# A change to a kernel

A Trainium2 kernel in raw Bass. Each change is traced through the code before it is run; then its result is given, and at the end why.

## The inputs

The reference program's inputs, by name, type and shape:

~~~text
x: float32 [1250, 1024]
src: int32 [20000]
dst: int32 [20000]
L0_gnn_W: float32 [1024, 1024]
L0_gnn_b: float32 [1024]
L0_mix_Wq: float32 [1024, 1024]
L0_mix_bq: float32 [1024]
L0_mix_Wk: float32 [1024, 1024]
L0_mix_bk: float32 [1024]
L0_mix_Wv: float32 [1024, 1024]
L0_mix_bv: float32 [1024]
L0_mix_Wo: float32 [1024, 1024]
L0_mix_bo: float32 [1024]
L0_mix_P: float32 [16, 64, 64]
L0_ffn_Wg: float32 [8, 1024, 128]
L0_ffn_Wu: float32 [8, 1024, 128]
L0_ffn_Wd: float32 [8, 128, 1024]
L0_ffn_Wr: float32 [1024, 8]
L0_ffn_temperature: float32 [1]
~~~

## The kernel

This version passes the check below. Parts that the changes do not touch are left out, as marked.

~~~python
from contextlib import ExitStack
import concourse.bass as bass
import numpy as np
from concourse import mybir
F32 = mybir.dt.float32
F32R = mybir.dt.float32r
F16 = mybir.dt.float16
I32 = mybir.dt.int32
ALU = mybir.AluOpType
ACT = mybir.ActivationFunctionType
AX_X = mybir.AxisListType.X
RMAX = bass.bass_isa.ReduceOp.max
P = 128
N = 1250
D = 1024
NT = (N + P - 1) // P
NP = NT * P
KC = D // P
W = D // 2
BANK = 512
HD = 64
E_EDGES = 20000
NCH = (E_EDGES + 4 * P - 1) // (4 * P) * 4
NEXP = 8
# ... lines 25 to 31 left out
NWIN = NP // WIN
SRCG = NP // 4
# ... lines 34 to 56 left out
    for hf in range(2):
# ... lines 58 to 68 left out
    for hf in range(2):
# ... lines 70 to 76 left out
OXL = OX + 40960
OW0 = OXL + 40960
OW1 = OW0 + 32768
OH = OW1 + 32768
OS = OH + 40960
OC = OS + 21536
# ... lines 83 to 85 left out
def gps_layer(nc, x, src, dst, wk_nat, wq_nat, pbd, bk_col, bq_col, wv_pan, bv, wh_pan, bh, wo_t, bo,
              wgu_pan, wd_pan, wr_t, temp, out):
    ctx = ExitStack()
    with ctx:
        def at(name, shape, dt, off):
            return nc.alloc_sbuf_tensor_at(name, shape, dt, offset=off)
        def sem(name):
            return ctx.enter_context(nc.semaphore(name))
# ... lines 94 to 104 left out
        m_d = dram("m_d", [2, 2, P, KC, W])
        c_d = dram("c_d", [NT, P, NP])
        x1_d = dram("x1_d", [NT, P, D])
        fb_d = dram("fb_d", [1, D])
        wx_d = dram("wx_d", [NEXP, NP])
        (ident, wr, wrs, zlog, wexp, dis, vscale, tmp_t, flag, degi, lnw, stats0, bqf, ones8) = lay_out((
            ("ident", [P, P], F32), ("wr", [P, KC * NEXP], F32), ("wrs", [P, KC, 2 * NEXP], F32R),
            ("zlog", [P, NT * NEXP], F32), ("wexp", [P, NT * NEXP], F32), ("dis", [P, NT], F32),
            ("vscale", [P, NT], F32), ("tmp_t", [P, 2], F32), ("flag", [P, 1], I32), ("degi", [P, 2], F32),
            ("lnw", [P, 2, 20], F32), ("stats0", [P, NT, 12], F32), ("bqf", [P, KC], F32),
# ... lines 115 to 117 left out
        wH = [at(f"w{k}_hi", [P, KC, W], F32R, (OW0, OW1)[k]) for k in range(2)]
        wL = [at(f"w{k}_lo", [P, KC, W], F32R, (OW0, OW1)[k] + 16384) for k in range(2)]
# ... lines 120 to 124 left out
        fbrow = at("fbrow", [1, D], F32, OH + 4 * 2048)
# ... lines 126 to 130 left out
        xb = at("xb", [P, 3, D], F32, OY)
        xn = at("xn", [P, 2, D], F32, OY + 12288)
# ... lines 133 to 150 left out
        woR = [at(f"woR{p}", [P, D], F32, OH + 8192 * p) for p in range(2)]
        woL = [at(f"woL{p}", [P, D], F32R, OH + 8192 * p) for p in range(2)]
        woH = [at(f"woH{p}", [P, D], F32R, OH + 8192 * p + 4096) for p in range(2)]
# ... lines 154 to 157 left out
        bhb = at("bhb", [P, D], F32, OS + 16896)
        htmp = at("htmp", [P, 2, W], F32, OS + 4096)
        qsetH = [at("qs0H", [P, KC, P], F32R, OS + 8192), at("qs1H", [P, KC, P], F32R, OXL + 20480),
                 at("qs2H", [P, KC, P], F32R, OW0 + 20480)]
        qsetL = [at("qs0L", [P, KC, P], F32R, OS + 12288), at("qs1L", [P, KC, P], F32R, OXL + 24576),
                 at("qs2L", [P, KC, P], F32R, OW0 + 24576)]
        xh = at("xh", [P, 3, W], F32, OXL + 28672)
        bob = [at("bob0", [P, W], F32, OXL + 34816), at("bob1", [P, W], F32, OW0 + 28672)]
        coff = [OX + 20480, OX + 30720, OW0, OW0 + 10240]
# ... lines 167 to 172 stand in the diff
        zTs, route_t, route_s, wT = lay_out((
            ("zTs", [2 * NEXP, NP], F32), ("route_t", [P, 9, NT * NEXP], F32), ("route_s", [P, 2, NT], F32),
            ("wT", [NT * NEXP, P], F32)), OW0, OW0 + 10240)
        r_inh, r_dist, r_zone, r_w, r_fb, r_c, r_eq, r_rank, r_mask = (route_t[:, k, :] for k in range(9))
# ... lines 177 to 181 left out
        hT7 = at("hT7", [P, 2, NP], F32R, OS)
        wB = at("wB", [P, 2, 418], F32, OS + 10240)
        sil = at("sil", [P, 2, 418], F32, OS + 10240 + 3360)
        prd = at("prd", [P, 2, 418], F32, OS + 10240 + 6720)
# ... lines 186 to 201 left out
        def bank(b, n=BANK):
            return ps[:, b * BANK:b * BANK + n]
        def job_bank(name):
            return bank(2 + JOB[name] % 3)
        PAIR = ((0, 1), (5, 6), (2, 3), (4, 7))
        D_BANK = (0, 1, 5, 6, 2, 3, 4, 7)
        in_x = [sem(f"in_x{k}") for k in range(3)]
        in_w = [[sem(f"in_w{k}_{piece}") for piece in range(4)] for k in range(2)]
# ... lines 210 to 219 left out
        m_st = [sem(f"m_st{k}") for k in range(2)]
        in_bh = sem("in_bh")
        in_m = [sem(f"in_m{k}") for k in range(2)]
        in_q = [sem(f"in_q{k}") for k in range(2)]
# ... lines 224 to 229 stand in the diff
        in_gu = [[sem(f"in_gu{k}_{g}") for g in range(2)] for k in range(2)]
        in_d = [sem(f"in_d{k}") for k in range(6)]
        in_o = [sem(f"in_o{k}") for k in range(4)]
        o_st = [sem(f"o_st{k}") for k in range(4)]
        ident_ok = sem("ident_ok")
        consts = sem("consts")
        ln_step = sem("ln_step")
# ... lines 237 to 273 left out
        h_lo = sem("h_lo")
# ... lines 275 to 277 left out
        g_done = sem("g_done")
        g_dr = sem("g_dr")
        a_done = sem("a_done")
        a_dr = sem("a_dr")
        x1s = sem("x1s")
# ... lines 283 to 307 left out
        wrs_ok = sem("wrs_ok")
        pads = sem("pads")
        CONSTS = 14 + 5 + len(set(SHARE))
        EDGE_MIN = 5
# ... lines 312 to 319 stand in the diff
                return eq, name[1] + 1
            return ev, JOBS_DVE[name] + 1
        def made(name):
            return mm_done, JOB[name] + 1
# ... lines 324 to 327 left out
        def _(sp):
# ... lines 329 to 338 left out
            def load_panel(k, source):
                for piece in range(4):
                    cols = slice(piece * 2 * W, (piece + 1) * 2 * W)
                    sp.dma_start(wR[k][:].rearrange("q k n -> q (k n)")[:, cols], source[:, cols])\
                        .then_inc(in_w[k][piece], 16)
# ... lines 344 to 352 left out
            sp.dma_start(bvb[:], bv[:, 0:W].to_broadcast([P, W])).then_inc(in_bv, 16)
            sp.dma_start(wr[:], wr_t).then_inc(in_bias, 16)
            sp.dma_start(tmp_t[:, 0:1], temp.to_broadcast([P, 1])).then_inc(in_bias, 16)
# ... lines 356 to 360 left out
            sp.dma_start(kbb[:], fb_d[:, 0:W].to_broadcast([P, W])).then_inc(in_kb, 16)
# ... lines 362 to 368 left out
            sp.dma_start(bvb[:], bv[:, W:D].to_broadcast([P, W])).then_inc(in_bv, 16)
# ... lines 370 to 375 left out
            sp.dma_start(kbb[:], fb_d[:, W:D].to_broadcast([P, W])).then_inc(in_kb, 16)
# ... lines 377 to 396 left out
            def store_m(g, h):
                k = 2 * g + h
                sp.wait_ge(*drained(("m", g, h)))
                sp.dma_start(m_d[h, 0, :, g, :], mH[:, k % 2, :].bitcast(F32)).then_inc(m_st[k % 2], 16)
                sp.dma_start(m_d[h, 1, :, g, :], mL[:, k % 2, :].bitcast(F32)).then_inc(m_st[k % 2], 16)
# ... lines 402 to 411 left out
            sp.dma_start(bhb[:], bh.to_broadcast([P, D])).then_inc(in_bh, 16)
# ... lines 413 to 426 left out
            sp.wait_ge(*made(("q", 23)))
            load_panel(1, wh_pan[1])
            for p in range(2):
# ... lines 430 to 440 stand in the diff
                    sp.wait_ge(g_done, i - 1)
                cols = slice(t * P, (t + 1) * P)
                sp.dma_start(qsetH[k][:].bitcast(F32), qT_d[0, :, :, cols].rearrange("k q n -> q k n"))\
                  .then_inc(in_q[i % 2], 16)
                sp.dma_start(qsetL[k][:].bitcast(F32), qT_d[1, :, :, cols].rearrange("k q n -> q k n"))\
# ... lines 446 to 452 stand in the diff
                t, k = i % NT, i // NT * 2 + i % 2
                if i >= 2:
                    sp.wait_ge(a_done, i - 1)
                sp.dma_start(cR[k][:], c_d[:, :, t * P:(t + 1) * P].rearrange("c q r -> q c r")).then_inc(in_c[i % 2], 16)
            def load_half(t):
                if t >= 3:
                    sp.wait_ge(x1_st[t % 3], 16 * (t // 3))
                    sp.wait_ge(x1s, t - 2)
                sp.dma_start(xh[:, t % 3, :], x[t][:, 0:W]).then_inc(in_xh[t % 3], 16)
# ... lines 462 to 475 stand in the diff
            def load_gu(e):
                p = e % 2
                if e >= 2:
                    sp.wait_ge(up_mm, 3 * (e - 1))
                for g in range(2):
                    source = wgu_pan[e // 4, g].rearrange("q (k n) -> q k n", n=W)[:, :, e % 4 * P:(e % 4 + 1) * P]
# ... lines 482 to 516 stand in the diff
                    sp.wait_ge(prod_step, 2 * (n - 2) + 1)
                first, last = CHUNKS[c]
                sp.dma_start(wB[:, n % 2, 0:last - first], wx_d[e:e + 1, first:last].to_broadcast([P, last - first]))\
                  .then_inc(in_wb[n % 2], 16)
# ... lines 521 to 534 left out
            def load_o(d):
# ... lines 536 to 538 left out
                sp.dma_start(ob[:, d % 4, :], x1_d[t][:, hf * W:(hf + 1) * W]).then_inc(in_o[d % 4], 16)
            load_d0(1)
            for k in range(3):
                sp.wait_ge(x1_st[k], 16 * (8, 6, 6)[k])
            for d in range(4):
                load_o(d)
            for piece in range(4):
                cols = slice(2 * piece, 2 * piece + 2)
                sp.dma_start(d1R[:, cols, :], wd_pan[1].rearrange("q (k n) -> q k n", n=W)[:, cols, :]).then_inc(in_d[2 + piece], 16)
# ... lines 548 to 556 left out
        def _(pool):
            for m in (ident, id16):
                pool.memset(m[:], 0.0).then_inc(ident_ok, 1)
            pool.wait_ge(ident_ok, 2)
            for m in (ident, id16):
# ... lines 562 to 564 left out
            def panel_lo(k, pieces=range(4)):
                for piece in pieces:
                    kcs = slice(2 * piece, 2 * piece + 2)
                    split[0] += 1
                    pool.wait_ge(pan_hi, split[0])
                    pool.tensor_tensor(wL[k][:, kcs, :], wR[k][:, kcs, :], wH[k][:, kcs, :].bitcast(F32),
                                       ALU.subtract).then_inc(pan_lo, 1)
            panel_lo(0)
            for m, value in ((idq, 0.0), (shifted, 0.0), (acc, 0.0), (qmask, 1.0), (key1, -1.0), (key2, -1.0),
                             (cmin, 1000.0), (cmax, -1.0), (kvF0, 0.0), (ones8, 0.0)):
                pool.memset(m[:], value).then_inc(consts, 1)
# ... lines 576 to 585 left out
            pool.tensor_tensor(idq[:], id16[:].unsqueeze(1).to_broadcast([P, 4, P]),
                               qmask[:].unsqueeze(2).to_broadcast([P, 4, P]), ALU.mult).then_inc(consts, 1)
# ... lines 588 to 607 left out
            for w in range(NWIN):
# ... lines 609 to 611 left out
                pool.tensor_tensor(acc[:], acc[:], cw[:, w % 3, :], ALU.add).then_inc(acc_step, 1)
# ... lines 613 to 637 left out
                if 14 <= j < 18:
                    panel_lo(0, (j - 14,))
            panel_lo(1)
            def add_bias(i):
# ... lines 642 to 648 stand in the diff
                    pool.tensor_tensor(xh[:, t % 3, :], xh[:, t % 3, :], bob[0][:], ALU.add).then_inc(x_in, 1)
            def count_low(i):
                k = i // NT * 2 + i % 2
                pool.wait_ge(c_hi, i + 1)
# ... lines 653 to 672 left out
            def down_low(k):
                lo, raw, hi = ((d0L[0], d0R[0], d0H[0]), (d0L[1], d0R[1], d0H[1]), (d1L, d1R, d1H))[k]
                for piece in range((2, 2, 4)[k]):
                    cols = slice(2 * piece, 2 * piece + 2)
                    pool.wait_ge(d_hi, 2 * k + piece + 1)
# ... lines 678 to 696 left out
        def _(act):
            for piece in range(4):
                cols = slice(piece * 2 * W, (piece + 1) * 2 * W)
                act.dma_start(wR[0][:].rearrange("q k n -> q (k n)")[:, cols], wv_pan[0][:, cols]).then_inc(in_w[0][piece], 16)
# ... lines 701 to 705 left out
            def ln1_sqrt(t):
                act.wait_ge(ln_step, LN_STEPS * t + 4)
                act.activation(lnw[:, t % 2, 15:16], lnw[:, t % 2, 14:15], ACT.Sqrt).then_inc(ln_sqrt, 1)
            def ln1_out(t):
                act.wait_ge(ln_step, LN_STEPS * (t + 1))
                if t >= 2:
                    act.wait_ge(t1_done, 2 * (t - 1))
                act.activation(xn[:, t % 2, :], xb[:, t % 3, :], ACT.Identity, scale=lnw[:, t % 2, 18:19],
                               bias=lnw[:, t % 2, 19:20]).then_inc(xn_done, 1)
# ... lines 715 to 718 left out
            def panel_hi(k, piece, use):
                kcs = slice(2 * piece, 2 * piece + 2)
                act.wait_ge(in_w[k][piece], 16 * use)
                act.activation(wH[k][:, kcs, :], wR[k][:, kcs, :], ACT.Copy).then_inc(pan_hi, 1)
            def fold_high(f, kc):
                name = ("fold", f, kc)
                act.wait_ge(*made(name))
                act.activation(wH[(1, 1, 0, 1)[f]][:, kc, :], job_bank(name), ACT.Copy).then_inc(fold_hi, 1)
# ... lines 727 to 733 left out
            for piece in range(1, 4):
                panel_hi(0, piece, 1)
# ... lines 736 to 742 left out
            act.activation(bqf[:], bank(5, KC), ACT.Copy, scale=1.0 / HD ** 0.5).then_inc(bias_ev, 1)
# ... lines 744 to 760 left out
            def features(hf, t):
                act.wait_ge(*drained(("k", hf, t)))
                act.activation(ktmp[:, t % 2, :], ktmp[:, t % 2, :], ACT.Relu, scale=vscale[:, t:t + 1])\
# ... lines 764 to 776 left out
            def q_feature(j):
# ... lines 778 to 784 left out
                act.activation(qF[c][:, 0:n], job_bank(name)[:, 0:n], ACT.Relu, scale=1.0 / HD ** 0.5,
# ... lines 786 to 824 left out
            def h_high(hf, t):
                act.wait_ge(*drained(("h", hf, t)))
                target = hH0[:, t, :] if hf == 0 else xnH[:, 0:4, t * P:(t + 1) * P]
                source = htmp[:, t % 2, :] if hf == 0 else htmp[:, t % 2, :].rearrange("q (k n) -> q k n", k=4)
                act.activation(target, source, ACT.Copy, scale=dis[:, t:t + 1]).then_inc(h_hi, 1)
# ... lines 830 to 842 left out
            def x2_hi(t, h):
                act.wait_ge(t2_done, 2 * t + h + 1)
                target = (x2H0[:, :, t * P:(t + 1) * P], xnH[:, 4:8, t * P:(t + 1) * P])[h]
                act.activation(target, bank(2 + h).rearrange("q (k n) -> q k n", k=4), ACT.Copy).then_inc(x2h, 1)
            def ln2_sqrt(t):
# ... lines 848 to 856 stand in the diff
                for g in range(2):
                    act.wait_ge(in_gu[p][g], 16 * (e // 2 + 1))
                    act.activation(guH[:, p, g], guR[:, p, g], ACT.Copy).then_inc(gu_hi, 1)
            def down_high(k):
                hi, raw = ((d0H[0], d0R[0]), (d0H[1], d0R[1]), (d1H, d1R))[k]
                for piece in range((2, 2, 4)[k]):
                    cols = slice(2 * piece, 2 * piece + 2)
                    act.wait_ge(in_d[2 + piece if k == 2 else k], 16)
                    act.activation(hi[:, cols, :], raw[:, cols, :], ACT.Copy).then_inc(d_hi, 1)
            count_high(0)
            for i in range(2 * NT):
# ... lines 868 to 882 stand in the diff
                act.wait_ge(a_done, 2 * NT)
                act.activation(zTs[:, first * P:last * P], bank((4, 7, 4)[k])[0:2 * NEXP, 0:(last - first) * P],
                               ACT.Copy).then_inc(z_out, 1)
            z_evac(0)
            z_evac(1)
# ... lines 888 to 893 stand in the diff
                act.wait_ge(gate_mm, n + 1)
                if n >= 2:
                    act.wait_ge(prod_step, 2 * (n - 2) + 2)
                act.activation(sil[:, n % 2, 0:cols], bank(PAIR[n % 4][0], cols), ACT.Silu).then_inc(silu_done, 1)
# ... lines 898 to 903 left out
            act.activation(r_inh, r_c, ACT.Exp, scale=-1.0).then_inc(rt_act, 1)
            act.wait_ge(rt, 6)
            act.activation(r_w, r_dist, ACT.Exp, scale=-1.0 / 0.1).then_inc(rt_act, 1)
            act.activation(r_fb, r_dist, ACT.Exp, scale=-1.0 / 0.3).then_inc(rt_act, 1)
# ... lines 908 to 910 left out
            for n in range(24):
# ... lines 912 to 915 left out
                if c == 2 and e + 2 < NEXP:
                    gu_high(e + 2)
# ... lines 918 to 922 left out
        def _(dve):
# ... lines 924 to 928 left out
            def refine(value, y, t, out_y, step, s):
                dve.tensor_tensor(t, y, y, ALU.mult).then_inc(step, 1)
                dve.wait_ge(step, s + 1)
                dve.tensor_tensor(t, t, value, ALU.mult).then_inc(step, 1)
                dve.wait_ge(step, s + 2)
                dve.tensor_scalar(t, t, -0.5, 1.5, ALU.mult, ALU.add).then_inc(step, 1)
# ... lines 935 to 940 stand in the diff
                dve.bn_stats(st[:, 0:6], xt_[:, 0:W]).then_inc(ln_step, 1)
                dve.bn_stats(st[:, 6:12], xt_[:, W:D]).then_inc(ln_step, 1)
                dve.wait_ge(ln_step, s + 2)
                dve.bn_aggr(st[:, 12:14], st[:, 0:12]).then_inc(ln_step, 1)
                dve.wait_ge(ln_step, s + 3)
                dve.tensor_scalar(st[:, 14:15], st[:, 13:14], EPS, None, ALU.add).then_inc(ln_step, 1)
            def ln1_finish(t):
                st, s = lnw[:, t % 2, :], LN_STEPS * t + 4
                dve.wait_ge(ln_sqrt, t + 1)
                if t >= 2:
# ... lines 951 to 957 stand in the diff
                for h in range(2):
                    dve.wait_ge(xh_done, 2 * t + h + 1)
                    cols = (slice(None), slice(4 * h, 4 * h + 4), slice(t * P, (t + 1) * P))
                    dve.tensor_tensor(xnL[cols], bank(h).rearrange("q (k n) -> q k n", k=4),
                                      xnH[cols].bitcast(F32), ALU.subtract).then_inc(xl_done, 1)
            def v_out(hf, t):
# ... lines 964 to 969 left out
                dve.tensor_tensor(vst[:, t, :], job_bank(name), bvb[:], ALU.add).then_inc(ev, 1)
            def k_out(hf, t):
# ... lines 972 to 977 left out
                dve.tensor_tensor(ktmp[:, t % 2, :], job_bank(name), kbb[:], ALU.add).then_inc(ev, 1)
            def fold_low(f, kc):
                name, w = ("fold", f, kc), (1, 1, 0, 1)[f]
                dve.wait_ge(fold_hi, fold_index(f, kc) + 1)
                dve.tensor_tensor(wL[w][:, kc, :], job_bank(name), wH[w][:, kc, :].bitcast(F32), ALU.subtract)\
                   .then_inc(ev, 1)
            def edges_convert():
# ... lines 985 to 988 left out
                edge(dve.tensor_scalar(dmin[:], d5F[:], 0.0, 1000.0, ALU.is_lt, ALU.mult))
                edge(dve.tensor_tensor(dmin[:], dmin[:], d5F[:], ALU.add))
                assert es[0] == EDGE_MIN
            def edges_keys():
# ... lines 993 to 995 left out
                edge(dve.tensor_scalar(vscale[:], rowid[:], float(N), 1.0 / HD ** 0.5, ALU.is_lt, ALU.mult))
                edge(dve.tensor_scalar(srcG[:], srcF[:], float(SRCG), None, ALU.is_ge))
                for g in (2, 3):
                    edge(dve.scalar_tensor_tensor(out=srcG[:], in0=srcF[:], scalar=float(g * SRCG), in1=srcG[:],
                                                  op0=ALU.is_ge, op1=ALU.add))
                edge(dve.scalar_tensor_tensor(out=key2[:, 0:NCH], in0=srcG[:], scalar=-float(SRCG), in1=srcF[:],
                                              op0=ALU.mult, op1=ALU.add))
                edge(dve.scalar_tensor_tensor(out=key1[:, 0:NCH], in0=srcG[:], scalar=float(WIN), in1=d31F[:],
                                              op0=ALU.mult, op1=ALU.add))
                edge(dve.scalar_tensor_tensor(out=key1[:, 0:NCH], in0=d5F[:], scalar=512.0, in1=key1[:, 0:NCH],
                                              op0=ALU.mult, op1=ALU.add))
# ... lines 1007 to 1011 left out
            def edges_inside(a):
                edge(dve.tensor_scalar(cin[:, a, :], iotaW[:], cmin[:, a:a + 1], None, ALU.is_ge))
                edge(dve.scalar_tensor_tensor(out=cin[:, a, :], in0=iotaW[:], scalar=cmax[:, a:a + 1],
                                              in1=cin[:, a, :], op0=ALU.is_le, op1=ALU.mult))
                for j in range(2):
                    edge(dve.tensor_scalar(cx[:, a, j, :], cin[:, a, :], chunk[:, a, j:j + 1], None, ALU.mult))
# ... lines 1018 to 1022 left out
            def edges_row():
                dve.wait_ge(range_mm, 3)
                edge(dve.tensor_scalar(row4[:, 0, :], bank(5)[0:1, 0:NWIN], 1000.0, float(NCH - 1), ALU.add, ALU.min))
                edge(dve.tensor_tensor(row4[:, 2, :], row4[:, 0, :], share[:], ALU.add))
                edge(dve.scalar_tensor_tensor(out=row4[:, 1, :], in0=row4[:, 2, :], scalar=1.0,
                                              in1=bank(5)[0:1, NWIN:2 * NWIN], op0=ALU.add, op1=ALU.max))
# ... lines 1029 to 1071 left out
            def kv_out(hf):
                target = (kvF0, kvF1)[hf]
# ... lines 1074 to 1076 left out
                for k in range(2):
                    own = slice(k * HD, (k + 1) * HD)
                    dve.tensor_copy(target[own, :, own], bank(5).rearrange("q (g m) -> q g m", g=4)[own, :, own])\
# ... lines 1080 to 1103 left out
            for j in range(24):
# ... lines 1105 to 1108 left out
                if j == 0:
                    for hf in range(2):
                        own = slice(4 * hf, 4 * hf + 4)
# ... lines 1112 to 1118 left out
                if j == 4:
# ... lines 1120 to 1122 left out
                    refine(dtmp[:, 0, :], dtmp[:, 2, :], dtmp[:, 3, :], dis[:], dg, 2)
                    dve.wait_ge(dg_max, 2)
                    dve.tensor_scalar(flag[:], degi[:, 1:2], float(EXACT_COUNT), None, ALU.is_gt).then_inc(dg_max, 1)
            def h_out(hf, t):
# ... lines 1127 to 1130 left out
                dve.tensor_tensor(htmp[:, t % 2, :], job_bank(name), bhb[:, hf * W:(hf + 1) * W], ALU.add)\
                   .then_inc(ev, 1)
            def h_low(hf, t):
# ... lines 1134 to 1136 left out
                else:
                    cols = slice(t * P, (t + 1) * P)
                    low, high = xnL[:, 0:4, cols], xnH[:, 0:4, cols]
                    source = htmp[:, t % 2, :].rearrange("q (k n) -> q k n", k=4)
                dve.scalar_tensor_tensor(out=low, in0=source, scalar=dis[:, t:t + 1], in1=high.bitcast(F32),
                                         op0=ALU.mult, op1=ALU.subtract).then_inc(h_lo, 1)
            dve.wait_ge(in_bh, 16)
            for c in range(3):
                dve.wait_ge(q_st[c], 32 * KC)
            for hf in range(2):
# ... lines 1147 to 1164 stand in the diff
                dve.bn_aggr(st[:, 12:14], stats0[:, t, :]).then_inc(x1s, 1)
                dve.wait_ge(x1s, s + 2)
                dve.tensor_scalar(st[:, 14:15], st[:, 13:14], EPS, None, ALU.add).then_inc(x1s, 1)
                dve.wait_ge(x1_sqrt, t + 1)
                if t >= 2:
# ... lines 1170 to 1176 stand in the diff
                    dve.wait_ge(x2h, 2 * t + h + 1)
                    cols = slice(t * P, (t + 1) * P)
                    low = (x2L0[:, :, cols], xnL[:, 4:8, cols])[h]
# ... lines 1180 to 1192 stand in the diff
                rs[0] += 1
                dve.wait_ge(rt, rs[0])
            def by_tile(m):
                return m.rearrange("q (t e) -> q t e", e=NEXP)
            def spread(m):
                return m.unsqueeze(2).to_broadcast([P, NT, NEXP])
# ... lines 1199 to 1202 left out
            dve.tensor_scalar(zlog[:], bank(7, NT * NEXP), tmp_t[:, 1:2], None, ALU.mult).then_inc(z_step, 1)
# ... lines 1204 to 1206 left out
            route(dve.tensor_scalar(r_inh, r_inh, 1.0, None, ALU.add))
            route(dve.reciprocal(r_inh, r_inh))
            route(dve.tensor_scalar(r_dist, r_inh, CENTER, None, ALU.subtract))
            route(dve.tensor_scalar(r_c, r_inh, -1.0, CENTER, ALU.mult, ALU.add))
            route(dve.tensor_tensor(r_dist, r_dist, r_c, ALU.max))
            route(dve.tensor_scalar(r_zone, zlog[:], ZONE_HIGH, None, ALU.is_le))
            route(dve.scalar_tensor_tensor(out=r_zone, in0=zlog[:], scalar=ZONE_LOW, in1=r_zone, op0=ALU.is_ge,
                                           op1=ALU.mult))
            dve.wait_ge(rt_act, 2)
            route(dve.tensor_tensor(r_w, r_w, r_zone, ALU.mult))
            route(dve.tensor_reduce(r_s, by_tile(r_w), AX_X, ALU.add))
# ... lines 1218 to 1222 left out
            for k in range(2):
                route(dve.tensor_reduce(r_s, by_tile(r_c), AX_X, ALU.max))
                route(dve.tensor_tensor(by_tile(r_eq), by_tile(r_c), spread(r_s), ALU.is_equal))
                route(dve.tensor_tensor(r_eq, r_eq, r_rank, ALU.mult))
                route(dve.tensor_reduce(r_s, by_tile(r_eq), AX_X, ALU.max))
                route(dve.tensor_tensor(by_tile(r_eq), by_tile(r_eq), spread(r_s), ALU.is_equal))
                if k == 0:
                    route(dve.tensor_copy(r_mask, r_eq))
                    route(dve.scalar_tensor_tensor(out=r_c, in0=r_eq, scalar=-2.0, in1=r_c, op0=ALU.mult,
                                                   op1=ALU.add))
            route(dve.tensor_tensor(r_mask, r_mask, r_eq, ALU.add))
            route(dve.tensor_tensor(r_fb, r_fb, r_mask, ALU.mult))
            def normalise(m):
                route(dve.tensor_reduce(r_s, by_tile(m), AX_X, ALU.add))
                route(dve.tensor_scalar(r_s, r_s, 1e-8, None, ALU.max))
                route(dve.reciprocal(r_s, r_s))
                route(dve.tensor_tensor(by_tile(m), by_tile(m), spread(r_s), ALU.mult))
            normalise(r_fb)
            route(dve.tensor_tensor(by_tile(r_fb), by_tile(r_fb), spread(r_none), ALU.mult))
            route(dve.tensor_scalar(r_none, r_none, -1.0, 1.0, ALU.mult, ALU.add))
            route(dve.tensor_tensor(by_tile(r_w), by_tile(r_w), spread(r_none), ALU.mult))
            route(dve.tensor_tensor(r_w, r_w, r_fb, ALU.add))
# ... lines 1245 to 1247 left out
            def product(n):
# ... lines 1249 to 1254 left out
                dve.tensor_tensor(prd[:, n % 2, 0:cols], bank(PAIR[n % 4][1], cols), wB[:, n % 2, 0:cols], ALU.mult)\
# ... lines 1256 to 1258 left out
                dve.tensor_tensor(prd[:, n % 2, 0:cols], prd[:, n % 2, 0:cols], sil[:, n % 2, 0:cols], ALU.mult)\
# ... lines 1260 to 1262 left out
            for d in range(2 * NT):
                dve.wait_ge(in_o[d % 4], 16 * (d // 4 + 1))
                dve.wait_ge(d_mm, d + 1)
                dve.tensor_tensor(ob[:, d % 4, :], bank(D_BANK[d % 8]), ob[:, d % 4, :], ALU.add).then_inc(d_dr, 1)
        @block.tensor
        def _(pe):
# ... lines 1269 to 1271 left out
            def transposes(t):
                pe.wait_ge(xn_done, t + 1)
                for h in range(2):
                    if t:
                        pe.wait_ge(xl_done, 2 * (t - 1) + h + 1)
                    for k in range(4):
                        kc = 4 * h + k
                        mm = pe.transpose(bank(h)[:, k * P:(k + 1) * P], xn[:, t % 2, kc * P:(kc + 1) * P], ident[:])
                    mm.then_inc(t1_done, 1)
# ... lines 1281 to 1283 left out
            def rows(name, t, w, ready=None):
                free_bank(name)
                target, cols = job_bank(name), slice(t * P, (t + 1) * P)
                for kc in range(KC):
                    if ready is not None and kc % 2 == 0:
                        pe.wait_ge(pan_lo, ready + kc // 2 + 1)
                    pe.matmul(target, xnH[:, kc, cols], wH[w][:, kc, :], start=(kc == 0), stop=False)
                    pe.matmul(target, xnH[:, kc, cols], wL[w][:, kc, :], start=False, stop=False)
                    mm = pe.matmul(target, xnL[:, kc, cols], wH[w][:, kc, :], start=False, stop=(kc == KC - 1))
                mm.then_inc(mm_done, 1)
            def fold(f, kc):
# ... lines 1295 to 1297 left out
                for g in range(4):
                    mm = pe.matmul(job_bank(name)[:, g * P:(g + 1) * P], foldin[:, n % 2, g, :],
                                   pbd_s[:, f % 2 * 4 + g, :], start=True, stop=True)
                mm.then_inc(mm_done, 1)
            def folded_biases():
# ... lines 1303 to 1306 left out
                for c in range(KC):
                    mm = pe.matmul(bank(5)[:, c:c + 1], pbd_s[:, c, :], bqc[:, c:c + 1], start=True, stop=True)
                mm.then_inc(bias_mm, 1)
            def chunk_windows():
                pe.wait_ge(edge_step, EDGE_MIN)
                pe.wait_ge(bias_ev, 1)
                for a, m in enumerate((d5F, dmin)):
                    pe.transpose(bank(6)[:, 2 * a * P:2 * a * P + P], m[:, 0:P], ident[:])
                    mm = pe.transpose(bank(6)[0:NCH - P, 2 * a * P + P:2 * a * P + 2 * P], m[:, P:NCH], ident[:])
                mm.then_inc(range_mm, 1)
            def window_chunks():
                pe.wait_ge(edge_step, EDGE_IN)
                for j in range(2):
                    for a in range(2):
                        col = (2 * j + a) * P
                        mm = pe.transpose(bank(7)[0:NWIN, col:col + P], cx[:, a, j, :], ident[:])
                mm.then_inc(range_mm, 1)
            def range_row():
                pe.wait_ge(edge_step, EDGE_PAIR)
                for j in range(2):
                    mm = pe.matmul(bank(5)[0:1, j * NWIN:(j + 1) * NWIN], first2[:, j:j + 1], ident[0:NWIN, 0:NWIN],
                                   start=True, stop=True)
                mm.then_inc(range_mm, 1)
# ... lines 1330 to 1344 left out
            def window(w):
                p, target = w % 2, bank(6 + w % 2, SRCG)
# ... lines 1347 to 1351 left out
                for n in range(SEEN[w], SEEN[w + 1]):
                    pe.wait_ge(hot_ready, n + 1)
                    pe.matmul(target, hot1[:, n % RING, :], hot2[:, n % RING, :], start=(n == SEEN[w]), stop=False)\
# ... lines 1355 to 1357 left out
                with pe.Fori(first + SHARE[w], stop):
                    n = pe.snap(rests[p])
                    pe.wait_ge(rest_ready[p], n + 1)
                    pe.matmul(target, rest1[:, p, :], rest2[:, p, :], start=False, stop=False)\
# ... lines 1362 to 1364 left out
                pe.matmul(target, idq[:, g, :], shifted[:, col:col + SRCG], start=False, stop=True)\
                  .then_inc(win_mm, 1)
            def kv(hf, t):
# ... lines 1368 to 1370 left out
                for g in range(4):
                    mm = pe.matmul(bank(5)[:, g * P:(g + 1) * P], vst[:, t, g * P:(g + 1) * P],
                                   ktmp[:, t % 2, g * P:(g + 1) * P], start=(t == 0 and g == 0),
                                   stop=(t == NT - 1 and g == 3))
                mm.then_inc(kv_done, 1)
# ... lines 1376 to 1392 left out
            def columns(name, m, c, w):
                free_bank(name)
                first, last = CHUNKS[c]
                target, block_cols = job_bank(name)[:, 0:last - first], slice(m % 4 * P, (m % 4 + 1) * P)
                for kc in range(KC):
                    pe.matmul(target, wH[w][:, kc, block_cols], xnH[:, kc, first:last], start=(kc == 0), stop=False)
                    pe.matmul(target, wH[w][:, kc, block_cols], xnL[:, kc, first:last], start=False, stop=False)
                    mm = pe.matmul(target, wL[w][:, kc, block_cols], xnH[:, kc, first:last], start=False,
                                   stop=(kc == KC - 1))
                mm.then_inc(mm_done, 1)
            def mixed(g, h):
                name, cols = ("m", g, h), slice(h * W, (h + 1) * W)
# ... lines 1405 to 1412 left out
            def degrees():
                pe.wait_ge(acc_step, NWIN)
                for c in range(NT):
                    g, col = c * P // SRCG, c * P % SRCG
                    if col + P <= SRCG:
                        mm = pe.matmul(bank(6)[:, c:c + 1], acc[:, col:col + P], qmask[:, g:g + 1], start=True, stop=True)
                    else:
                        for r, cols, q in ((0, slice(col, SRCG), g), (HD, slice(0, HD), g + 1)):
                            mm = pe.matmul(bank(6)[r:r + HD, c:c + 1], acc[:, cols], qmask[:, q:q + 1], start=True,
                                           stop=True)
                mm.then_inc(deg_mm, 1)
# ... lines 1424 to 1436 left out
            for hf in range(2):
                for t in range(NT):
                    rows(("h", hf, t), t, hf, ready=8 + 4 * hf if t == 0 else None)
            def mixture(i):
# ... lines 1441 to 1447 stand in the diff
                    pe.matmul(bank(i % 2), qsetH[k][:, kc, :], wH[hf][:, kc, :], start=(kc == 0), stop=False)
                    pe.matmul(bank(i % 2), qsetH[k][:, kc, :], wL[hf][:, kc, :], start=False, stop=False)
                    mm = pe.matmul(bank(i % 2), qsetL[k][:, kc, :], wH[hf][:, kc, :], start=False, stop=(kc == KC - 1))
                mm.then_inc(g_done, 1)
            def aggregate(i):
# ... lines 1453 to 1457 left out
                target = bank(5 + i % 2) if hf == 0 else bank(5 + i % 2).rearrange("q (k n) -> q k n", k=4)
                pe.wait_ge(c_hi, i + 1)
                pe.wait_ge(c_lo, i + 1)
                if i % NT == 0:
                    pe.wait_ge(h_lo, NT * (hf + 1))
                if i >= 2:
                    pe.wait_ge(a_dr, i - 1)
                for c in range(NT):
                    pe.matmul(target, cH[k][:, c, :], h_rows(True, c), start=(c == 0), stop=False)
                with pe.If(big != 0):
                    for c in range(NT):
                        pe.matmul(target, cL[k][:, c, :], h_rows(True, c), start=False, stop=False)
                for c in range(NT):
                    mm = pe.matmul(target, cH[k][:, c, :], h_rows(False, c), start=False, stop=(c == NT - 1))
                mm.then_inc(a_done, 1)
            def x2_transposes(t):
                pe.wait_ge(x2n, t + 1)
                for h in range(2):
                    if t:
# ... lines 1477 to 1483 stand in the diff
                cols, n = slice(first * P, last * P), (last - first) * P
                target = bank((4, 7, 4)[k])
                pe.wait_ge(x2l, 2 * last)
# ... lines 1487 to 1490 left out
                for kc in range(KC):
                    pe.matmul(target[0:2 * NEXP, 0:n], wrs[:, kc, :], x2H(kc)[:, cols], start=(kc == 0), stop=False)
                    mm = pe.matmul(target[0:NEXP, 0:n], wrs[:, kc, 0:NEXP], x2L(kc)[:, cols], start=False,
                                   stop=(kc == KC - 1))
                mm.then_inc(z_mm, 1)
            def logits():
                pe.wait_ge(z_out, 3)
                for t in range(NT):
                    mm = pe.matmul(bank(7)[:, t * NEXP:(t + 1) * NEXP], zTs[:, t * P:(t + 1) * P], ones8[:], start=True,
                                   stop=True)
                mm.then_inc(zs_mm, 1)
# ... lines 1502 to 1511 left out
            def expert(n, g):
                e, c = n // 3, n % 3
                p, (first, last) = e % 2, CHUNKS[c]
                target = bank(PAIR[n % 4][g], last - first)
# ... lines 1516 to 1520 left out
                for kc in range(KC):
                    high, low = guH[:, p, g, kc, :], guL[:, p, g, kc, :]
                    pe.matmul(target, high, x2H(kc)[:, first:last], start=(kc == 0), stop=False)
                    pe.matmul(target, high, x2L(kc)[:, first:last], start=False, stop=False)
                    mm = pe.matmul(target, low, x2H(kc)[:, first:last], start=False, stop=(kc == KC - 1))
# ... lines 1526 to 1533 stand in the diff
            logits()
            for n in range(1, 3):
                for g in range(2):
                    expert(n, g)
            pe.wait_ge(rt, ROUTE_STEPS)
            pe.transpose(bank(4)[0:NT * NEXP, 0:P], wexp[:], ident[:]).then_inc(wT_mm, 1)
# ... lines 1540 to 1543 left out
            def down(d, first, last):
                hf, t = d // NT, d % NT
                target, cols = bank(D_BANK[d % 8]), slice(t * P, (t + 1) * P)
# ... lines 1547 to 1552 left out
                for e in range(first, last):
# ... lines 1554 to 1565 left out
                    pe.matmul(target, hi[:, cols], high, start=(e == 0), stop=False)
                    pe.matmul(target, hi[:, cols], low, start=False, stop=False)
                    mm = pe.matmul(target, lo[:, cols], high, start=False, stop=(e == KC - 1))
                if last == KC:
                    mm.then_inc(d_mm, 1)
# ... lines 1571 to 1579 left out
def _layouts(np, x, src, dst, L0_gnn_W, L0_gnn_b, L0_mix_Wq, L0_mix_bq, L0_mix_Wk, L0_mix_bk, L0_mix_Wv, L0_mix_bv,
# ... lines 1581 to 1587 left out
    xp = np.zeros((NP, D), dtype=x.dtype)
# ... lines 1589 to 1593 left out
    gate_up = np.stack([_panels(w.transpose(1, 0, 2).reshape(D, D), np) for w in (L0_ffn_Wg, L0_ffn_Wu)], axis=1)
    return [xp.reshape(NT, P, D), edges(src), edges(dst), rows(L0_mix_Wk), rows(L0_mix_Wq), pbd,
            L0_mix_bk.reshape(KC, P).T, L0_mix_bq.reshape(KC, P).T, _panels(L0_mix_Wv.T, np),
            L0_mix_bv.reshape(1, D), _panels(L0_gnn_W.T, np), L0_gnn_b.reshape(1, D),
            L0_mix_Wo.T.reshape(KC, P, D), L0_mix_bo.reshape(1, D), gate_up,
            _panels(L0_ffn_Wd.reshape(D, D), np), rows(L0_ffn_Wr).reshape(P, KC * NEXP),
            L0_ffn_temperature.reshape(1, 1)]
def kernel(**inputs):
# ... lines 1602 to 1610 left out
    args.append(nc.dram_tensor("out", (NT, P, D), F32, kind="ExternalOutput").ap())
    gps_layer(nc, *args)
    r = run_bass_kernel_spmd(nc, [arrays], core_ids=[0])
    return r.results[0]["out"].reshape(NP, D)[:N]
~~~

## The check

Each version is built for the chip and then run in the instruction-level simulator with its race detector on. The run must end, and the outputs must be finite and agree with the reference within bounds. A version can fail by a data race, a semaphore race, a deadlock, NaN or inf, wrong values, a read of memory that it has not written, or a refusal by the build. The simulator fills memory that was never written with NaN and refuses most reads of bytes that still belong to an earlier tile. The race detector takes semaphore waits and drains, with what follows from them, as order. Queue order serves between TensorE's matmuls and transposes, except in the row-tile case below; on another engine it does not order a compute instruction's write after an earlier compute instruction's read, whatever the distance. It also counts as data races, when nothing orders them, two engines on one PSUM bank and 32-partition quadrant, reads included; two matmuls from different row tiles of one tiling mode into one bank and quadrant; and two Pool instructions in which different Q7 cores both read or both write the same 16 partitions, the cores being counted from each operand's start partition. A wait on an engine's compute instruction covers its earlier compute instructions. Most reads of SBUF or PSUM bytes last written under another tensor's name are refused, padding included.

## Change 1, to the kernel above

~~~diff
--- before.py
+++ after.py
@@ -167,6 +167,7 @@
         cR = [at(f"cR{k}", [P, NT, P], F32, coff[k]) for k in range(4)]
         cL = [at(f"cL{k}", [P, NT, P], F32R, coff[k]) for k in range(4)]
         cH = [at(f"cH{k}", [P, NT, P], F32R, coff[k] + 5120) for k in range(4)]
+        xz = at("xz", [P, D], F32, OS + 8192)
         xt = [at(f"xt{k}", [P, D], F32, OS + (0, 4096, 16384)[k]) for k in range(3)]
         x2H0 = at("x2H0", [P, 4, NP], F32R, OH)
         x2L0 = at("x2L0", [P, 4, NP], F32R, OH + 20480)
@@ -224,6 +225,8 @@
         in_c = [sem(f"in_c{k}") for k in range(2)]
         in_bo = sem("in_bo")
         in_xh = [sem(f"in_xh{k}") for k in range(3)]
+        in_rest = [sem(f"in_rest{k}") for k in range(3)]
+        in_sum = [sem(f"in_sum{k}") for k in range(3)]
         x1_st = [sem(f"x1_st{k}") for k in range(3)]
         wx_st = sem("wx_st")
         in_wb = [sem(f"in_wb{k}") for k in range(2)]
@@ -312,8 +315,8 @@
         EDGE_IN = 14 + 4 + 8
         EDGE_PAIR = EDGE_IN + 2
         EDGE_STEPS = EDGE_PAIR + 4
-        LN_STEPS = 10
-        X2_STEPS = 9
+        LN_STEPS = 9
+        X2_STEPS = 8
         ROUTE_STEPS = 47
         def drained(name):
             if name[0] == "q":
@@ -430,11 +433,10 @@
                 sp.wait_ge(m_st[p], 32 * KC)
             for c in range(3):
                 sp.wait_ge(q_st[c], 32 * KC)
-            def load_m(h):
-                for half in range(2):
-                    cols = slice(4 * half, 4 * half + 4)
-                    sp.dma_start(wH[h][:, cols, :].bitcast(F32), m_d[h, 0, :, cols, :]).then_inc(in_m[h], 16)
-                    sp.dma_start(wL[h][:, cols, :].bitcast(F32), m_d[h, 1, :, cols, :]).then_inc(in_m[h], 16)
+            def load_m(h, piece):
+                cols = slice(2 * piece, 2 * piece + 2)
+                sp.dma_start(wH[h][:, cols, :].bitcast(F32), m_d[h, 0, :, cols, :]).then_inc(in_m[h], 16)
+                sp.dma_start(wL[h][:, cols, :].bitcast(F32), m_d[h, 1, :, cols, :]).then_inc(in_m[h], 16)
             def load_q(i):
                 t, k = i % NT, (0, 1, 0, 2)[i // NT * 2 + i % 2]
                 if i >= 2:
@@ -446,7 +448,8 @@
                   .then_inc(in_q[i % 2], 16)
             load_q(0)
             sp.wait_ge(*made(("h", 0, NT - 1)))
-            load_m(0)
+            for piece in range(4):
+                load_m(0, piece)
             for w in range(NWIN - 3, NWIN):
                 sp.wait_ge(c_st[w % 3], 16 * (w // 3 + 1))
             def load_c(i):
@@ -462,14 +465,14 @@
             def store_half(t):
                 sp.wait_ge(a_dr, t + 1)
                 sp.dma_start(x1_d[t][:, 0:W], xh[:, t % 3, :]).then_inc(x1_st[t % 3], 16)
-            def load_full(t):
+            def load_rest(t):
                 if t >= 3:
                     sp.wait_ge(t2_done, 2 * (t - 2))
-                else:
-                    for k in range(3):
-                        sp.wait_ge(x1_st[k], 16 * (4, 3, 3)[k])
-                sp.dma_start(xt[t % 3][:, 0:W], x1_d[t][:, 0:W]).then_inc(in_xh[t % 3], 16)
-                sp.dma_start(xt[t % 3][:, W:D], x[t][:, W:D]).then_inc(in_xh[t % 3], 16)
+                sp.dma_start(xt[t % 3][:, W:D], x[t][:, W:D]).then_inc(in_rest[t % 3], 16)
+            def load_sum(t):
+                if t < 3:
+                    sp.wait_ge(x1_st[t], 16 * (4, 3, 3)[t])
+                sp.dma_start(xt[t % 3][:, 0:W], x1_d[t][:, 0:W]).then_inc(in_sum[t % 3], 16)
             def store_full(t):
                 sp.wait_ge(a_dr, NT + t + 1)
                 sp.dma_start(x1_d[t][:, W:D], xt[t % 3][:, W:D]).then_inc(x1_st[t % 3], 16)
@@ -482,35 +485,43 @@
                     sp.dma_start(guR[:, p, g], source).then_inc(in_gu[p][g], 16)
             sp.wait_ge(*made(("h", 1, NT - 1)))
             load_c(0)
+            load_q(1)
             load_half(0)
             sp.dma_start(bob[0][:], bo[:, 0:W].to_broadcast([P, W])).then_inc(in_bo, 16)
-            load_q(1)
+            load_c(1)
             load_half(1)
             load_half(2)
-            load_c(1)
-            load_m(1)
             for i in range(2 * NT):
-                t = i % NT
-                if i == NT - 2:
-                    sp.wait_ge(g_done, NT)
-                    sp.dma_start(bob[1][:], bo[:, W:D].to_broadcast([P, W])).then_inc(in_bo, 16)
+                t = i - NT
                 if i + 2 < 2 * NT:
                     load_q(i + 2)
-                    load_c(i + 2)
-                else:
+                if 1 <= i <= NT:
+                    store_half(i - 1)
+                elif i > NT:
+                    store_full(t - 1)
+                if 1 <= i and i + 1 < 2 * NT:
+                    load_c(i + 1)
+                if 2 <= i < NT - 1:
+                    load_half(i + 1)
+                if 1 <= i <= 4:
+                    load_m(1, i - 1)
+                if i == 5:
+                    sp.wait_ge(h_lo, 2 * NT)
+                if 5 <= i < 8:
+                    load_rest(i - 5)
+                if i == NT:
+                    sp.dma_start(bob[1][:], bo[:, W:D].to_broadcast([P, W])).then_inc(in_bo, 16)
+                    load_sum(1)
+                    load_sum(2)
+                if i == NT + 1:
+                    load_sum(0)
+                if t >= 2 and t + 1 < NT:
+                    load_rest(t + 1)
+                    load_sum(t + 1)
+                if i + 2 >= 2 * NT:
                     sp.wait_ge(g_done, 2 * NT)
                     load_gu(i + 2 - 2 * NT)
-                if i < NT:
-                    store_half(t)
-                    if t >= 1 and t + 2 < NT:
-                        load_half(t + 2)
-                else:
-                    store_full(t)
-                if i == NT - 1:
-                    for k in range(3):
-                        load_full(k)
-                if i > NT and t + 2 < NT:
-                    load_full(t + 2)
+            store_full(NT - 1)
             def load_wb(n):
                 e, c = n // 3, n % 3
                 if n >= 2:
@@ -642,7 +653,7 @@
                 hf, t = i // NT, i % NT
                 pool.wait_ge(in_bo, 16 * (hf + 1))
                 if hf:
-                    pool.wait_ge(in_xh[t % 3], 16 * (4, 3, 3)[t % 3] + 32 * (t // 3 + 1))
+                    pool.wait_ge(in_rest[t % 3], 16 * (t // 3 + 1))
                     pool.tensor_tensor(xt[t % 3][:, W:D], xt[t % 3][:, W:D], bob[1][:], ALU.add).then_inc(x_in, 1)
                 else:
                     pool.wait_ge(in_xh[t % 3], 16 * (t // 3 + 1))
@@ -848,9 +859,12 @@
                 act.wait_ge(x1s, NT + X2_STEPS * t + 3)
                 act.activation(lnw[:, t % 2, 15:16], lnw[:, t % 2, 14:15], ACT.Sqrt).then_inc(x1_sqrt, 1)
             def ln2_out(t):
-                act.wait_ge(x1s, NT + X2_STEPS * t + 9)
-                act.wait_ge(x1_st[t % 3], 16 * ((4, 3, 3)[t % 3] + t // 3 + 1))
-                act.activation(xt[t % 3][:], xt[t % 3][:], ACT.Identity, scale=lnw[:, t % 2, 18:19],
+                target = xz if t == NT - 1 else xt[t % 3]
+                act.wait_ge(x1s, NT + X2_STEPS * (t + 1))
+                act.wait_ge(in_sum[t % 3], 16 * (t // 3 + 1))
+                if t < NT - 1:
+                    act.wait_ge(x1_st[t % 3], 16 * ((4, 3, 3)[t % 3] + t // 3 + 1))
+                act.activation(target[:], xt[t % 3][:], ACT.Identity, scale=lnw[:, t % 2, 18:19],
                                bias=lnw[:, t % 2, 19:20]).then_inc(x2n, 1)
             def gu_high(e):
                 p = e % 2
@@ -868,15 +882,17 @@
                 t = i - NT
                 if i + 1 < 2 * NT:
                     count_high(i + 1)
+                if t == NT - 1:
+                    ln2_sqrt(t)
                 if t >= 1:
                     for h in range(2):
                         x2_hi(t - 1, h)
-                if i == 2 * NT - 1:
-                    for e in range(2):
-                        gu_high(e)
+                if 0 <= t < NT - 1:
+                    ln2_sqrt(t)
                 if t >= 0:
-                    ln2_sqrt(t)
                     ln2_out(t)
+                if t == NT - 2:
+                    gu_high(0)
             def z_evac(k):
                 first, last = ((0, 4), (4, 7), (7, 10))[k]
                 act.wait_ge(z_mm, k + 1)
@@ -888,6 +904,7 @@
             for h in range(2):
                 x2_hi(NT - 1, h)
             z_evac(2)
+            gu_high(1)
             def gate(n):
                 c = n % 3
                 cols = CHUNKS[c][1] - CHUNKS[c][0]
@@ -935,6 +952,13 @@
                 dve.wait_ge(step, s + 3)
                 dve.tensor_tensor(out_y, y, t, ALU.mult).then_inc(step, 1)
                 dve.wait_ge(step, s + 4)
+            def refine_row(value, y, t, out_y, step, s):
+                dve.tensor_scalar(t, y, y, value, ALU.mult, ALU.mult).then_inc(step, 1)
+                dve.wait_ge(step, s + 1)
+                dve.tensor_scalar(t, t, -0.5, 1.5, ALU.mult, ALU.add).then_inc(step, 1)
+                dve.wait_ge(step, s + 2)
+                dve.tensor_scalar(out_y, y, t, None, ALU.mult).then_inc(step, 1)
+                dve.wait_ge(step, s + 3)
             def ln1_stats(t):
                 xt_, st, s = xb[:, t % 3, :], lnw[:, t % 2, :], LN_STEPS * t
                 dve.wait_ge(in_x[t % 3], 16 * (t // 3 + 1))
@@ -951,7 +975,7 @@
                     dve.wait_ge(xn_done, t - 1)
                 dve.reciprocal(st[:, 16:17], st[:, 15:16]).then_inc(ln_step, 1)
                 dve.wait_ge(ln_step, s + 1)
-                refine(st[:, 14:15], st[:, 16:17], st[:, 17:18], st[:, 18:19], ln_step, s + 1)
+                refine_row(st[:, 14:15], st[:, 16:17], st[:, 17:18], st[:, 18:19], ln_step, s + 1)
                 dve.tensor_scalar(st[:, 19:20], st[:, 12:13], st[:, 18:19], -1.0, ALU.mult, ALU.mult)\
                    .then_inc(ln_step, 1)
             def x_low(t):
@@ -1147,18 +1171,21 @@
                 for t in range(NT):
                     h_out(hf, t)
                     h_low(hf, t)
-            def mix(i):
-                hf, t = i // NT, i % NT
-                target = xt[t % 3][:, W:D] if hf else xh[:, t % 3, :]
+            def mix_target(i):
+                return xt[i % NT % 3][:, W:D] if i >= NT else xh[:, i % NT % 3, :]
+            def add_mixture(i):
                 dve.wait_ge(x_in, i + 1)
                 dve.wait_ge(g_done, i + 1)
-                dve.tensor_tensor(target, bank(i % 2), target, ALU.add).then_inc(g_dr, 1)
+                dve.tensor_tensor(mix_target(i), bank(i % 2), mix_target(i), ALU.add).then_inc(g_dr, 1)
+            def add_sums(i):
                 dve.wait_ge(g_dr, i + 1)
                 dve.wait_ge(a_done, i + 1)
-                dve.scalar_tensor_tensor(out=target, in0=bank(5 + i % 2), scalar=dis[:, t:t + 1], in1=target,
-                                         op0=ALU.mult, op1=ALU.add).then_inc(a_dr, 1)
+                dve.scalar_tensor_tensor(out=mix_target(i), in0=bank(5 + i % 2), scalar=dis[:, i % NT:i % NT + 1],
+                                         in1=mix_target(i), op0=ALU.mult, op1=ALU.add).then_inc(a_dr, 1)
+            def sum_stats(i):
+                hf, t = i // NT, i % NT
                 dve.wait_ge(a_dr, i + 1)
-                dve.bn_stats(stats0[:, t, 6 * hf:6 * hf + 6], target).then_inc(x1s, 1)
+                dve.bn_stats(stats0[:, t, 6 * hf:6 * hf + 6], mix_target(i)).then_inc(x1s, 1)
             def ln2(t):
                 st, s = lnw[:, t % 2, :], NT + X2_STEPS * t
                 dve.wait_ge(x1s, s + 1)
@@ -1170,7 +1197,7 @@
                     dve.wait_ge(x2n, t - 1)
                 dve.reciprocal(st[:, 16:17], st[:, 15:16]).then_inc(x1s, 1)
                 dve.wait_ge(x1s, s + 4)
-                refine(st[:, 14:15], st[:, 16:17], st[:, 17:18], st[:, 18:19], x1s, s + 4)
+                refine_row(st[:, 14:15], st[:, 16:17], st[:, 17:18], st[:, 18:19], x1s, s + 4)
                 dve.tensor_scalar(st[:, 19:20], st[:, 12:13], st[:, 18:19], -1.0, ALU.mult, ALU.mult).then_inc(x1s, 1)
             def x2_low(t):
                 for h in range(2):
@@ -1180,13 +1207,19 @@
                     high = (x2H0[:, :, cols], xnH[:, 4:8, cols])[h]
                     dve.tensor_tensor(low, bank(2 + h).rearrange("q (k n) -> q k n", k=4), high.bitcast(F32),
                                       ALU.subtract).then_inc(x2l, 1)
+            add_mixture(0)
             for i in range(2 * NT):
                 t = i - NT
-                if t >= 1:
+                if i + 1 < 2 * NT:
+                    add_mixture(i + 1)
+                add_sums(i)
+                if 1 <= t < NT - 1:
                     x2_low(t - 1)
-                mix(i)
+                sum_stats(i)
                 if t >= 0:
                     ln2(t)
+                if t == NT - 1:
+                    x2_low(t - 1)
             x2_low(NT - 1)
             def route(ins):
                 ins.then_inc(rt, 1)
@@ -1441,7 +1474,7 @@
                 hf, k = i // NT, (0, 1, 0, 2)[i // NT * 2 + i % 2]
                 pe.wait_ge(in_q[i % 2], 32 * (i // 2 + 1))
                 if i % NT == 0:
-                    pe.wait_ge(in_m[hf], 64)
+                    pe.wait_ge(in_m[hf], 128)
                 if i >= 2:
                     pe.wait_ge(g_dr, i - 1)
                 for kc in range(KC):
@@ -1477,7 +1510,7 @@
                         pe.wait_ge(x2l, 2 * (t - 1) + h + 1)
                     for k in range(4):
                         kc = 4 * h + k
-                        mm = pe.transpose(bank(2 + h)[:, k * P:(k + 1) * P], xt[t % 3][:, kc * P:(kc + 1) * P], ident[:])
+                        mm = pe.transpose(bank(2 + h)[:, k * P:(k + 1) * P], (xz if t == NT - 1 else xt[t % 3])[:, kc * P:(kc + 1) * P], ident[:])
                     mm.then_inc(t2_done, 1)
             def router(k):
                 first, last = ((0, 4), (4, 7), (7, 10))[k]
@@ -1526,8 +1559,8 @@
                 mm.then_inc((gate_mm, up_mm)[g], 1)
             router(0)
             router(1)
+            pe.wait_ge(a_dr, 2 * NT)
             x2_transposes(NT - 1)
-            pe.wait_ge(a_dr, 2 * NT)
             expert(0, 0)
             router(2)
             expert(0, 1)
~~~

### Trace

1. Hunks in order.
 - `xz` at OS+8192, 4096 bytes.
 - New `in_rest[3]`, `in_sum[3]`.
 - `LN_STEPS` 10→9, `X2_STEPS` 9→8.
 - `load_m(h, piece)`: two DMAs each on `in_m[h]`.
 - `load_full` split into `load_rest` (xt cols W:D) and `load_sum` (xt cols 0:W from `x1_d`).
 - SP main loop reordered; the `g_done` NT wait is gone.
 - Pool `add_bias` waits on `in_rest`.
 - ACT `ln2_out` writes `xz` for t=9; `ln2_sqrt` and `gu_high` move.
 - `refine_row` has three steps instead of four.
 - DVE `mix` is split into `add_mixture`, `add_sums` and `sum_stats`, and the loop is reordered.
 - PE: `in_m` 128, transposes read `xz` at t=9, and the `a_dr` wait comes earlier.

2. Step counts. ln1: 2 stats, aggr, eps, reciprocal, 3 in `refine_row`, 1 last = 9. ln2: `sum_stats` gives NT+8t+1, aggr +2, eps +3, reciprocal +4, refine +5 to +7, last +8. `ln2_out` waits NT+8(t+1), which for t=9 is 90, the total. `ln2_sqrt` waits +3. The counts agree.

3. Operands of `refine_row`. `tensor_scalar(t, y, y, value, mult, mult)` has two [P,1] fp32 pointer scalars in SBUF; the Trainium skill (VectorE perf modes page) asks only that the two share a dtype. It computes y·y·value, then -0.5t+1.5, then y·t, each after a wait on the step before. The same formula results.

4. Does `xz` tread on live bytes? OS+8192..12288 is exactly `qs0H`. Its last mixture is i=18 (even, hf=1, k=0). `ln2_out(9)` waits x1s 90, issued after `add_mixture(19)`, which waits g_done 20, so mixture 18 has read. ACT writes all of `xz` under that name before PE reads it behind x2n 10. `wB` and `hT7` come later: `wB` is fed from `wx_d`, whose data follows the routing, hence the transposes. No fault in the write of `xz`.

5. `load_rest(0..2)` at i=5,6,7 writes OS+2048.., OS+6144.. and OS+18432.., over `htmp` and `bhb`. `sp.wait_ge(h_lo, 2 * NT)` stands before them, and `h_low(1,9)` follows every `h_out`; it reads beside `h_high` output. Closed for the printed tensors.

6. The removed `g_done` NT wait: `load_c(10)` uses k=2 at OW0, over wH[0]. It is now issued at i=9, after `load_q(11)` in the same pass, which waits g_done ≥ 10. All ten hf=0 mixtures are over. `bob[1]` at OW0+28672 comes at i=10, later still. Closed.

7. DVE and ACT cycles. Trip i=10: DVE `add_mixture(11)` needs x_in 12, from `load_rest(1)` at i=6 and bob1 at SP i=10. SP at i=10 waits a_dr 10 (`add_sums(9)`) and a_done 10 for `load_c(11)`; `add_sums(9)` follows `add_mixture(10)`, which also needs x_in 11, hence bob1, which SP issues only at i=10 after `store_half(9)`. Does that close a circle? `store_half(9)` at SP i=10 waits a_dr 10. DVE at i=9 runs `add_mixture(10)` before `add_sums(9)`. `add_mixture(10)` waits x_in 11. Pool `add_bias(10)` has hf=1 and waits in_bo 32. The only second increment of `in_bo` is the bob[1] DMA at SP i=10, which stands after `store_half(9)`.

8. Following that circle with numbers. SP at i=10: `load_q(12)` waits g_done 11; `if 1 <= i <= NT: store_half(i - 1)` is `store_half(9)`, `sp.wait_ge(a_dr, 10)`. The bob[1] load comes afterwards in the `if i == NT` block. DVE at i=9: `if i + 1 < 2 * NT: add_mixture(10)`, whose first line is `dve.wait_ge(x_in, 11)`; only then `add_sums(9)`, the tenth a_dr increment. Pool: x_in 11 is the eleventh add, `pool.wait_ge(in_bo, 16 * (hf + 1))` = 32. `in_bo` has 16 from bob[0]; the printed code raises it nowhere else, and `in_bo` increments in the old version were these same two. SP waits for DVE, DVE for Pool, Pool for SP.

9. Could another instruction break it? DVE runs its queue in order, so `add_sums(9)` cannot pass the wait. `a_dr` is incremented only in `add_sums`; its value after i=8 is 9. The SP wait is unconditional. In the old loop bob[1] was issued at i=NT-2 and `mix(9)` did not need x_in 11, so no circle existed. Even `load_q(12)` (g_done 11) asks PE for mixture 10, which needs g_dr 9 only, so it does not matter. The circle is independent of timing.

10. A second place, later in time. At i=11 `store_full(0)` increments `x1_st[0]`, then `load_sum(0)` waits 64. `load_half(9)` has confirmed 48, so the last 16 should come from `store_half(9)`, issued at i=10. The Trainium skill (DMA page, on why a DMA adds 16) warns of two DMAs in flight on one semaphore. Whether this would be a semaphore race depends on whether SP knows `store_half(9)` complete when it issues `store_full(0)`, which is not traced here; i=11 lies beyond the stop at i=10.

11. The rest. `in_m` 4×32=128 matches. `x1_st` totals stay 8,6,6. The wait before `x2_transposes(9)` on a_dr 20 follows from aggregate 19 and closes no circle. `store_full(9)` reads xt0 while ACT no longer waits for it; `hT7` lies over those bytes, and the lines that would order its write are left out.

12. Weighing: the circle of steps 7 to 9 is met first, on every schedule, before the wait of step 10. The forecast is a deadlock at SP i=10: SP on a_dr 10, DVE on x_in 11, Pool on in_bo 32.

Verdict before the run: it deadlocks (chance of passing: 2 in 100).

### Result

The version deadlocked.

~~~text
DeadlockException: Deadlock detected!
simulate(): machine quiescent with 40 timeline(s) still parked — deadlock:
  core 0 I-1233: parked on SemWait { wait: SyncWait { sync_type: semaphore, id: 136, ant_name: Some("in_bo"), wait_mode: sem_ge_imm, wait_value: Some(32), wait_reg: None }, receive_overhead_ns: 8 }
  core 0 I-12393: parked on SemWait { wait: SyncWait { sync_type: semaphore, id: 217, ant_name: Some("g_dr"), wait_mode: sem_ge_imm, wait_value: Some(11), wait_reg: None }, receive_overhead_ns: 29 }
~~~

## Trying a fix

Steps 7 to 9 found it: `in_bo` 32 is Pool's wait; `g_dr` 11 fits `mixture(12)`. A repair loads `bob[1]` before `store_half(9)`, after `g_done` 10: trip 9. Step 10's open question about `x1_st[0]` is avoided by an earlier `load_sum(0)`; step 11's open `hT7` order by one wait.

~~~diff
--- before.py
+++ after.py
@@ -510,9 +510,9 @@
                 if 5 <= i < 8:
                     load_rest(i - 5)
+                if i == NT - 1:
+                    sp.dma_start(bob[1][:], bo[:, W:D].to_broadcast([P, W])).then_inc(in_bo, 16)
                 if i == NT:
-                    sp.dma_start(bob[1][:], bo[:, W:D].to_broadcast([P, W])).then_inc(in_bo, 16)
                     load_sum(1)
                     load_sum(2)
-                if i == NT + 1:
                     load_sum(0)
                 if t >= 2 and t + 1 < NT:
@@ -527,4 +527,6 @@
                 if n >= 2:
                     sp.wait_ge(prod_step, 2 * (n - 2) + 1)
+                if e == NEXP - 1:
+                    sp.wait_ge(x1_st[0], 16 * 8)
                 first, last = CHUNKS[c]
                 sp.dma_start(wB[:, n % 2, 0:last - first], wx_d[e:e + 1, first:last].to_broadcast([P, last - first]))\
~~~

In trip 9 `load_q(11)` has waited for `g_done` 10, so `bob[1]` may overwrite `wL[0]`, and `store_half(8)` needs only `add_mixture(9)`. Pool can then reach `x_in` 11. `load_sum(0)` waits for 64 before `store_full(0)` is issued. The wait for 128 follows `store_full(9)` and closes no circle. The main risk is the trips past 10, which have not run, and the left-out TensorE and Pool loops; a pass is likelier than not. Chance of passing: 77 in 100.

The patched version passed the check.

The pass confirms that issuing `bob[1]` in trip 9 breaks the circle; the patched version was not run on a chip. "needs only `add_mixture(9)`" is false: `a_dr` 9 comes from `add_sums(8)`, which also waits for `a_done` 9. The other two edits, the earlier `load_sum(0)` and the wait for 128, were not tested alone. The 128 wait guesses at left-out lines. Putting `add_sums(9)` before `add_mixture(10)` would also break this circle.

## Why change 1 failed

The rule comes from the code: each queue runs in order, and a wait holds whatever follows it, the load that another queue needs included. Before the change `mix(9)` asked Pool only for `x_in` 10, and `bob[1]` was issued at `NT - 2`, behind its own wait for `g_done`, so the load stood behind no wait for the tenth sum.

The same waits would hang a chip (not run).

The trace in hindsight. The forecast was right: steps 7 to 9 reach the real circle, and step 8 decides it with the reported `in_bo` value 32.

Step 10 leaves open whether `store_half(9)` is known complete when `store_full(0)` is issued, on which the wait for 64 turns. The failing run stopped before that wait, and the patched version issues `load_sum(0)` before `store_full(0)`, so neither run tests it.

Step 5 is loose in "over `htmp` and `bhb`": OS+2048..4096 lies in neither, since `htmp` begins at OS+4096; its earlier users are not traced.

Step 9 is loose in "needs g_dr 9 only": `mixture(10)` also waits for `in_q[0]` and for `in_m[1]` at 128, whose loads SP issues before trip 10.

Step 11 leaves the `hT7` order to left-out lines. The patched version adds a wait for `store_full(9)` before the last expert's `wB` loads, so its pass does not show whether the left-out lines would have been enough.

To carry over. When a loop is reordered so that one engine starts the next item before finishing the present one, follow that item's inputs back through every queue, and check that no load feeding them is issued behind a wait for the present item's result.
